# A change to a kernel

A Trainium2 kernel in raw Bass. Each change is traced through the code before it is run; then its result is given, and at the end why.

## The inputs

From the reference program:

~~~python
kernel_name = 'mk_macaron_d1_jaxref_r8_57dfd8'
~~~

The reference program's inputs, by name, type and shape:

~~~text
L0_attn_hidden_states: float32 [4, 1024, 128]
L0_attn_Wq: float32 [128, 128]
L0_attn_bq: float32 [128]
L0_attn_Wk: float32 [128, 128]
L0_attn_bk: float32 [128]
L0_attn_Wv: float32 [128, 128]
L0_attn_bv: float32 [128]
L0_attn_Wo: float32 [128, 128]
L0_attn_bo: float32 [128]
L0_ffn_gate_w: float32 [8, 128]
L0_ffn_w_gate: float32 [8, 512, 128]
L0_ffn_w_up: float32 [8, 512, 128]
L0_ffn_w_down: float32 [8, 128, 512]
~~~

## The kernel

This version passes the check below. Parts that the changes do not touch are left out, as marked.

~~~python
import numpy as np
import concourse.bass as bass
from concourse import mybir
from concourse.alu_op_type import AluOpType as ALU
from contextlib import ExitStack
F32 = mybir.dt.float32
BF16 = mybir.dt.bfloat16
I32 = mybir.dt.int32
ACT = mybir.ActivationFunctionType
AX = mybir.AxisListType
B, N, D = 4, 1024, 128
E, I = 8, 512
CAP = N // E * 2
H, HD = 16, 8
P = 128
CH = N // P
T = B * CH
IC = I // P
SH = CAP // P
HB = 2
HT = HB * CH
ROWS_H = HB * E
EPS = 1e-5
SCALE = float(HD) ** -0.5
G = 4
NQ = B * G
ROUNDS = 10
NF = 11 + ROUNDS
NIT = 4 * E
RUN = 2 * E
# ... lines 31 to 34 left out
def tables():
    place = {}
    for n in range(NF):
        place[divmod(3 + n, 4)] = ("f", 1, n)
    place[8, 0] = ("s", 0)
    for m in range(1, 5):
# ... lines 41 to 53 stand in the diff
    order += [place[at] for at in sorted(place) if at[0] >= RUN]
    side = {key: i for i, key in enumerate(order)}
    behind = {(8, 20): ("p", 0, 0), (8, 23): ("p", 0, 1), (12, 20): ("p", 1, 0), (12, 23): ("p", 1, 1),
              (14, 16): ("f", 2, 0), (14, 19): ("f", 2, 1), (14, 22): ("f", 2, 2), (14, 25): ("f", 2, 3),
              (14, 29): ("f", 2, 4)}
    ring, m = {}, 0
    for q in range(NQ):
# ... lines 61 to 67 left out
    for u, at in ((4, 22), (5, 28), (6, 36), (7, 40)):
        for i in range(4):
            window[divmod(at + i, 32)] = ("PR", u, i)
    win = {window[at]: i for i, at in enumerate(sorted(window))}
    return place, late, side, behind, ring, m, window, win
def program(nc, t, x1, out, zd, qk, vp, md, ud, dd, rd):
    ctx = ExitStack()
    with ctx:
# ... lines 76 to 79 left out
        def sem(name):
            return ctx.enter_context(nc.semaphore(name))
        place, late, side, behind, ring, RINGS, window, win = tables()
        X = sb("X", [P, T, D], F32)
# ... lines 84 to 86 left out
        Z = sb("Z", [P, HT, D], F32)
# ... lines 88 to 96 left out
        earlier = sb("earlier", [P, P], BF16)
# ... lines 98 to 135 left out
        onehot = sb("onehot", [P, HB, CH, CAP], BF16)
        row = sb("row", [P, HB * SH], F32)
        idx = [sb(f"idx{i}", [P, HB * SH], I32) for i in range(6)]
        idxo = [sb(f"idxo{i}", [P, HB * SH], I32) for i in range(6)]
        gain = [sb(f"gain{i}", [P, HB * SH], F32) for i in range(6)]
        xg = [sb(f"xg{i}", [P, HB * SH, D], F32) for i in range(2)]
        wg = [sb(f"wg{i}", [P, I], F32) for i in range(2)]
        wu = [sb(f"wu{i}", [P, I], F32) for i in range(2)]
        wd = [sb(f"wd{i}", [P, IC, D], F32) for i in range(2)]
# ... lines 145 to 147 left out
        wq = sb("wq", [P, 2, D], F32)
        wqT = sb("wqT", [P, 2, D], F32)
        wr = sb("wr", [P, 2, D], F32)
        bq = sb("bq", [P, 2], F32)
        br = sb("br", [P, 2], F32)
        wv = sb("wv", [P, D], F32)
        bvc = sb("bvc", [P, 1], F32)
        bvb = sb("bvb", [P, D], F32)
        wo = sb("wo", [P, D], F32)
        bo = sb("bo", [P, D], F32)
# ... lines 158 to 166 left out
        U = [sb(f"U{i}", [P, N], F32) for i in range(3)]
# ... lines 168 to 177 left out
        ye = Pt[:, 0, 1, :].rearrange("p (k d) -> p k d", d=D)
        ye = [ye[:, 0:4, :], ye[:, 4:8, :]]
        sg = Pt[:, 1, 0, :].rearrange("p (i n) -> p i n", i=2)
        hid = [Pt[:, 2 + i, :, :].rearrange("p a (b n) -> p (a b) n", b=2) for i in range(2)]
        pS = pb("pS", [P, 3, 512])
        pA = [pb(f"pA{i}", [P, 2, 512]) for i in range(2)]
        pO = pb("pO", [P, 512])
        pG = [pS[:, 0, :], pS[:, 1, :]]
# ... lines 186 to 191 stand in the diff
        s_x = [sem(f"x{b}") for b in range(B)]
        s_copy = sem("copy")
        s_fill = sem("fill")
        s_ve = sem("ve")
        s_sd = sem("sd")
        s_shift = sem("shift")
        s_zlo = sem("zlo")
        s_zhi = sem("zhi")
        s_zst = sem("zst")
        s_side = sem("side")
# ... lines 202 to 212 left out
        s_idx = sem("idx")
# ... lines 214 to 216 left out
        s_xt = sem("xt")
        s_gate = sem("gate")
        s_up = sem("up")
        s_silu = sem("silu")
        s_hid = sem("hid")
# ... lines 222 to 227 stand in the diff
        s_win = sem("win")
        s_winr = sem("winr")
        s_v = sem("v")
        s_vs = sem("vs")
        s_vst = sem("vst")
# ... lines 233 to 251 left out
        s_S = sem("S")
        s_exp = sem("exp")
        s_pv = sem("pv")
        s_U = sem("U")
# ... lines 256 to 265 left out
        def bank_of_use(key):
            return pA[ring[key] % 2][:, 0, :] if key in ring else sidebank
        def written(key):
            return (s_A, ring[key] + 1) if key in ring else (s_side, side[key] + 1)
        def was_read(key):
            return (s_Ar, ring[key] + 3) if key in ring else (s_room, side[key] + 1)
# ... lines 272 to 280 left out
        def batches(j):
            h = j // E % 2
            return 2 * h, 2 * h + 1
        def adds_before(j):
            return 256 * (j // RUN) + 32 * (j % E)
# ... lines 286 to 289 left out
        def _(sp):
# ... lines 291 to 294 left out
            def load_weights(j):
                if j >= 2:
                    sp.wait_ge(s_down, j - 1)
# ... lines 298 to 300 left out
                sp.dma_start(wd[p][:, :, :], t["w_down"][e].rearrange("(i p) d -> p i d", p=P)).then_inc(s_w[p], 16)
            def store_z(i):
                sp.wait_ge(s_zlo, i + 1)
                sp.wait_ge(s_zhi, i + 1)
# ... lines 305 to 320 left out
            for h in range(2):
                sp.dma_start(x1[h], t["x"][h * HB * N:(h + 1) * HB * N, :]).then_inc(s_copy, 16)
# ... lines 323 to 335 left out
            def store_values(b):
                if b < 2:
                    sp.wait_ge(*was_read(("s", 10 * b + 14)))
# ... lines 339 to 342 left out
            def load(q):
# ... lines 344 to 355 left out
                for op, dst, blocks in ((0, Qst[k], ((0, 0, 3), (3, 0, 2), (5, 0, 1))),
                                        (1, Kst[k], ((0, 0, 1), (1, 0, 1), (2, 0, 1), (3, 1, 1), (4, 1, 1), (5, 2, 1)))):
                    for r in range(2):
                        rows = qk[op][:, r].rearrange("q k (d j) n -> q (k d) (j n)", j=2)[q]
                        for block, part, n in blocks:
                            sp.dma_start(dst[64 * r + 8 * block:64 * r + 8 * (block + n), :, :].rearrange("p j n -> p (j n)"),
                                         rows[8 * part:8 * (part + n), :]).then_inc(s_ld[k], 16)
# ... lines 363 to 371 left out
            def store(q):
                k = q % 3
                sp.wait_ge(s_U, 2 * q + 3)
# ... lines 375 to 377 left out
            def load_results(b):
                end = min(G * (b + 1), NQ - 1)
                for k in range(3):
                    sp.wait_ge(s_ust[k], 16 + 128 * len(range(k, end, 3)))
                if b >= 2:
                    sp.wait_ge(*written(("p", b - 2, 1)))
                sp.dma_start(num[0:32 * (end - G * b), b % 2, :],
                             ud[b * G:end].rearrange("q h d n -> (q h d) n")).then_inc(s_nd[b % 2], 16)
                if b < B - 1:
                    sp.dma_start(dens[:, :], dd[b * G:end].rearrange("q h (s n) -> (q h s) n", n=P)).then_inc(s_nd[b % 2], 16)
# ... lines 388 to 398 left out
            def last_group(half):
                cols = slice(half * 512, (half + 1) * 512)
                sp.wait_ge(s_U, 2 * NQ + half)
                for a, kind in ((num, 0), (den, 1)):
                    for h in range(4):
                        sp.dma_start(a[96 + 8 * h:104 + 8 * h, 1, cols],
                                     U[(NQ - 1) % 3][32 * h + 8 * kind:32 * h + 8 * kind + 8, cols]).then_inc(s_nd[1 - half], 16)
            def write_out(b):
                sp.wait_ge(*was_read(("p", b, 1)))
# ... lines 408 to 410 left out
            for b in range(2):
                sp.wait_ge(s_scat[b], 256)
# ... lines 413 to 424 left out
            for b in range(2, B):
                sp.wait_ge(s_scat[b], 256)
# ... lines 427 to 438 left out
            for q in range(1, NQ):
# ... lines 440 to 442 left out
                if q + 2 < NQ:
# ... lines 444 to 447 left out
                if q + 1 < NQ:
# ... lines 449 to 465 left out
            for j in range(19, NIT):
                load_weights(j)
        @block.gpsimd
        def _(pool):
# ... lines 470 to 475 left out
            for n, (a, value) in enumerate(rows):
                GP.memset(a, value).then_inc(s_rows, 1)
                pool.wait_ge(s_rows, n + 1)
            def gather(j):
                p = j % 2
                if j % E == 0:
                    pool.wait_ge(s_zst, 32 * (j // E + 1))
                pool.wait_ge(s_idx, j + 1)
                if j >= 2:
                    pool.wait_ge(s_xtr, j - 1)
                pool.sem_inc(s_held, 1)
                for k in range(HB * SH):
                    pool.indirect_dma_start(
                        xg[p][:, k, :], None, zd[j // E % 2], bass.IndirectOffsetOnAxis(idx[j % 6][:, k:k + 1], 0)
                    ).then_inc(s_gath[p], 16)
            def scatter(j):
                acc = x1[j // E] if j < RUN else out
# ... lines 493 to 506 stand in the diff
                    ).then_inc(s_scat[batches(j)[k // SH]], 16)
            def gains(hh):
                v = vals[hh % 2][:, :, :, :].rearrange("p t e k -> p (t e) k")
                flat = lambda a: a[:, :, :].rearrange("p c r -> p (c r)")
                pool.wait_ge(s_const, 16 * 8)
# ... lines 512 to 515 left out
                GP.tensor_tensor(half[:, :, :], affc[:, :, :], halves[:, :, :], ALU.mult).then_inc(s_vals, 1)
# ... lines 517 to 532 left out
            def products(u):
                pool.wait_ge(s_winr, win["PR", u, 1] + 1)
                GP.tensor_tensor(scr[:, u % 2, :], scr[:, u % 2, :], cos[:, :], ALU.mult).then_inc(s_mul, 1)
                pool.wait_ge(s_winr, win["PR", u, 3] + 1)
                GP.tensor_tensor(scr[:, 2 + u % 2, :], scr[:, 2 + u % 2, :], sin[:, :], ALU.mult).then_inc(s_mul, 1)
            def maxima(q):
                pool.wait_ge(s_mx, q + 1)
                pool.wait_ge(s_mt, q + 1)
                GP.tensor_tensor(mparts[:, :, 0, :], mx[:, :, :], onesm[:, :, :], ALU.mult).then_inc(s_pool, 1)
# ... lines 542 to 544 left out
                GP.tensor_tensor(mparts[:, :, 1, :], mres[:, :, :], onesm[:, :, :], ALU.mult).then_inc(s_pool, 1)
                pool.wait_ge(s_pool, 3 * q + 3)
                GP.tensor_tensor(mparts[:, :, 2, :], mres[:, :, :], mparts[:, :, 1, :], ALU.subtract).then_inc(s_mp, 1)
            def add_bias(b):
                pool.wait_ge(s_zhi, B + b + 1)
# ... lines 550 to 552 left out
            def normalise(i):
                pool.wait_ge(s_shift, i + 1)
                pool.wait_ge(*turned(i - 2))
                pool.wait_ge(s_zst, 64)
                for n in range(CH):
                    r = i % B * CH + n
                    last = GP.tensor_scalar(Z[:, i % 2 * CH + n, :], X[:, r, :], mv[:, r, 0:1], rstd[:, r:r + 1],
                                            ALU.subtract, ALU.mult)
                    if n == CH // 2 - 1:
                        last.then_inc(s_zlo, 1)
                last.then_inc(s_zhi, 1)
            pool.wait_ge(s_fill, 2)
            gains(0)
            gather(0)
            gather(1)
            pool.wait_ge(s_aconst, 16 * 10)
            GP.tensor_tensor(bvb[:, :], ones[:, :], bvc[:, 0:1].to_broadcast([P, D]), ALU.mult).then_inc(s_bvb, 1)
            for it in range(RUN):
                if it + 2 < RUN:
                    gather(it + 2)
# ... lines 573 to 576 left out
            scatter(RUN - 1)
# ... lines 578 to 600 left out
            def context(b):
                pool.wait_ge(s_nd[b % 2], 32 * (b // 2 + 1))
                pool.wait_ge(s_den[b % 2], 256 * (b // 2 + 1))
                GP.tensor_tensor(num[:, b % 2, :], num[:, b % 2, :], den[:, b % 2, :], ALU.mult).then_inc(s_ctx, 1)
            for q in range(1, NQ):
# ... lines 606 to 612 left out
                if q == 13:
                    normalise(8)
                    normalise(9)
                if q == 14:
                    gains(2)
# ... lines 618 to 629 stand in the diff
            for b in range(B):
                pool.wait_ge(s_scat[b], 512)
        @block.scalar
        def _(act):
            S = nc.scalar
# ... lines 635 to 652 stand in the diff
                    act.wait_ge(*written(key))
                    S.activation(ZT[:, n * 512:(n + 1) * 512], sidebank, ACT.Copy).then_inc(s_room, 1)
                elif n == 4:
                    act.wait_ge(*was_read(key))
                    S.activation(lexp[:, :, :], lsub[:, :, :], ACT.Exp).then_inc(s_lexp, 1)
                elif n < 7:
                    act.wait_ge(*written(key))
                    S.activation(affT[:, (n - 5) * 512:(n - 4) * 512], sidebank, ACT.Copy).then_inc(s_room, 1)
# ... lines 661 to 677 left out
            def setup(m):
                key = ("s", m)
                if 1 <= m < 5:
                    act.wait_ge(*written(key))
                    S.activation(ZT[:, (m - 1) * 512:m * 512], sidebank, ACT.Copy).then_inc(s_room, 1)
                elif m >= 5 and (m - 5) % 5 == 4:
                    u = (m - 5) // 5
                    act.wait_ge(*written(key))
                    values_out(u, sidebank).then_inc(s_room, 1)
                    high(u)
            def between(it, k):
                key = place.get((it, k))
# ... lines 690 to 693 left out
                if (it, k) == (0, 0):
                    deviation(2)
                    deviation(3)
                if (it, k) == (0, 1):
                    normalise(2)
                if (it, k) == (0, 2):
                    normalise(3)
                if (it, k) == (9, 3):
                    deviation(4)
                    deviation(5)
                if (it, k) == (10, 0):
                    normalise(4)
                if (it, k) == (10, 2):
                    normalise(5)
                if (it, k) == (12, 2):
# ... lines 709 to 720 stand in the diff
                    act.wait_ge(s_up, 4 * (j - 1))
                S.activation(xt[:, j % 2, :], pT, ACT.Copy).then_inc(s_xt, 1)
            def expert(it):
                last = it + 1 in (RUN, NIT)
                for u in range(IC):
                    n = 4 * it + u
                    act.wait_ge(s_gate, n + 1)
                    if n >= 2:
                        act.wait_ge(s_hid, n - 1)
# ... lines 730 to 735 left out
                    if u == 2:
                        if not last:
                            turn_tokens(it + 1)
                        between(it, 3)
                between(it, 4)
            deviation(0)
            normalise(0, 4)
            deviation(1)
            normalise(1, 4)
# ... lines 745 to 748 left out
            turn_tokens(0)
            for it in range(RUN):
# ... lines 751 to 769 left out
            deviation(6)
            deviation(7)
            act.wait_ge(s_sd, 8)
            S.activation(warm[:, :], sd[:, 0:8], ACT.Exp)
            normalise(6)
# ... lines 775 to 806 left out
            act.nop().then_inc(s_U, 1)
            def result(q, half):
                k = q % 3
                act.wait_ge(s_pv, 16 * q + 8 * half + 12)
                act.wait_ge(s_ust[k], 128 * (q // 3) + 16)
                S.activation(U[k][:, half * 512:(half + 1) * 512], pO[:, :], ACT.Copy).then_inc(s_U, 1)
            def group(q):
                k = q % 3
                for s in range(16):
                    for j in range(2):
                        act.wait_ge(s_S, 32 * q + 2 * s + j + 1)
                        act.wait_ge(s_pv, 16 * q + s + 1)
# ... lines 819 to 825 left out
                        if 4 * s + 2 * j + 2 == TURN and q + 1 < NQ:
# ... lines 827 to 837 left out
                    if q == 12 and s == 1:
                        deviation(8)
                        deviation(9)
                        act.wait_ge(s_sd, 10)
                        S.activation(warm[:, :], sd[:, 0:8], ACT.Exp)
                    if q == 13 and s == 11:
# ... lines 844 to 854 stand in the diff
        def _(pe):
            M = nc.tensor
            done = [0]
            def open_bank(key):
                if key in ring:
# ... lines 860 to 866 left out
            def front(hh, n):
                bank, sem = open_bank(("f", hh, n))
                i = 2 * hh + (n // 2 if n < 4 else 0) + (4 if hh >= 2 else 0)
                if n < 4:
                    pe.wait_ge((s_zlo, s_zhi)[n % 2], i + 1)
                    for k in range(4):
                        last = M.transpose(bank[:, k * P:(k + 1) * P], Z[:, 4 * n + k, :], ident[:, :])
                elif n == 4:
                    pe.wait_ge(*was_read(("f", hh, 3)))
                    for k in range(HT):
                        last = M.matmul(bank[:, k * E:(k + 1) * E], ZT[:, k * P:(k + 1) * P], gate_t[:, :], start=True, stop=True)
                elif n < 7:
                    if n == 5:
                        pe.wait_ge(s_aff, hh + 1)
                    for k in range(4):
                        last = M.matmul(bank[:, k * P:(k + 1) * P], aff[:, 4 * (n - 5) + k, :, :].rearrange("p j r -> p (j r)"),
                                        ident[:, :], start=True, stop=True)
                elif n == 7:
                    pe.wait_ge(s_affc, hh + 1)
                    for k in range(4):
                        last = M.matmul(bank[32 * k:32 * k + 32, 0:P], affc[:, 2 * k:2 * k + 2, :].rearrange("p c r -> p (c r)"), ident[:, :],
                                        start=True, stop=True, tile_position=(0, 32 * k))
                elif n < 8 + ROUNDS:
                    pe.wait_ge(s_cnt, (ROUNDS + 2) * hh + n - 7)
                    last = M.matmul(bank[:, 0:1], same_try[:, :], passed[:, :], start=True, stop=True)
                elif n == 8 + ROUNDS:
                    pe.wait_ge(s_cnt, (ROUNDS + 2) * hh + ROUNDS + 1)
                    M.matmul(bank[:, 0:1], same_row[:, :], cgt[:, :], start=True, stop=True)
                    last = M.matmul(bank[:, 1:2], earlier[:, :], ceq[:, :], start=True, stop=True)
                elif n == 9 + ROUNDS:
                    pe.wait_ge(s_cnt, (ROUNDS + 2) * hh + ROUNDS + 2)
                    last = M.matmul(bank[:, 0:1], earlier[:, :], csel[:, :], start=True, stop=True)
                else:
                    pe.wait_ge(s_slotp, hh + 1)
                    last = M.matmul(bank[:, 0:P], slotp[:, :], identb[:, :], start=True, stop=True)
                last.then_inc(sem, 1)
            def project(op, w, a, bank):
                return M.matmul(bank, w[:, op, :], ZT[:, a * 512:(a + 1) * 512], start=True, stop=True)
# ... lines 905 to 910 left out
            def setup(m):
# ... lines 912 to 919 left out
                elif m < 5:
                    pe.wait_ge((s_zhi, s_zlo)[m % 2], 4 + (m - 1) // 2 + 1)
                    for k in range(4):
                        last = M.transpose(bank[:, k * P:(k + 1) * P], Z[:, 4 * (m - 1) + k, :], ident[:, :])
                else:
                    u, i = divmod(m - 5, 5)
                    if i == 0:
                        pe.wait_ge(*was_read(("s", 2 * (u // 2) + 2)))
# ... lines 928 to 932 left out
            def project_out(b, g):
                bank, sem = open_bank(("p", b, g))
                pe.wait_ge(s_ctx, b + 1 if b < 3 else b + 1 + g)
                for k in range(4):
                    last = M.matmul(bank[:, k * D:(k + 1) * D], num[:, b % 2, (4 * g + k) * P:(4 * g + k + 1) * P], wo[:, :],
                                    start=True, stop=True)
                last.then_inc(sem, 1)
            def use(key):
                if key[0] == "f":
                    front(key[1], key[2])
                elif key[0] == "s":
                    setup(key[1])
                else:
                    project_out(key[1], key[2])
            def between(it, k):
                if (it, k) in place:
                    use(place[it, k])
            def compact(j):
                if j:
                    pe.wait_ge(s_idx, j)
                if j % E == 0:
                    pe.wait_ge(s_vals, 6 * (j // E + 1))
                for b in range(HB):
                    pe.wait_ge(s_onehot, 2 * j + b + 1)
                    for s in range(SH):
                        for c in range(CH):
                            last = M.matmul(pI[:, (b * SH + s) * 5:(b * SH + s + 1) * 5],
                                            onehot[:, b, c, s * P:(s + 1) * P], vals[j // E % 2][:, c * HB + b, j % E, :],
                                            start=(c == 0), stop=(c == CH - 1))
                last.then_inc(s_comp, 1)
            def turn_tokens(j):
                pe.wait_ge(s_gath[j % 2], 64 * (j // 2 + 1))
                if j:
                    pe.wait_ge(s_xt, j)
                for k in range(4):
                    last = M.transpose(pT[:, k * P:(k + 1) * P], xg[j % 2][:, k, :], ident[:, :])
                last.then_inc(s_xtr, 1)
            def gate_up(it, u):
                p, n = it % 2, 4 * it + u
                if u == 0:
                    pe.wait_ge(s_xt, it + 1)
                    pe.wait_ge(s_w[p], 48 * (it // 2 + 1))
                if n >= 2:
                    pe.wait_ge(s_hid, n - 1)
                M.matmul(pG[u % 2], wg[p][:, u * P:(u + 1) * P], xt[:, p, :], start=True, stop=True).then_inc(s_gate, 1)
                M.matmul(pU[u % 2], wu[p][:, u * P:(u + 1) * P], xt[:, p, :], start=True, stop=True).then_inc(s_up, 1)
            def down(j, ks):
                p = j % 2
                if ks[0] == 0:
                    pe.wait_ge(s_hid, 4 * j + 4)
                    if j:
                        pe.wait_ge(s_ye, j)
                for k in ks:
                    for i in range(IC):
                        last = M.matmul(pY[:, k * D:(k + 1) * D], hid[p][:, i, k * P:(k + 1) * P], wd[p][:, i, :],
# ... lines 988 to 1004 stand in the diff
                if not last:
                    turn_tokens(it + 1)
# ... lines 1007 to 1016 stand in the diff
            pe.wait_ge(s_const, 16 * 8)
            for n in range(8, NF):
                front(0, n)
            compact(0)
            compact(1)
            turn_tokens(0)
            for it in range(RUN):
                expert(it)
            def piece(q, a):
                k, j, c, half = q % 3, a // 16, (a // 2) % 8, a % 2
                pe.wait_ge(s_Ar, ring[q, a] + 1)
                for r in range(2):
                    last = M.matmul(pA[ring[q, a] % 2][:, r, :], Qst[k][64 * r:64 * r + 48, j, c * P:(c + 1) * P],
                                    Kst[k][64 * r:64 * r + 48, j, half * 512:(half + 1) * 512], start=True, stop=True)
                last.then_inc(s_A, 1)
                if (q, a) in behind:
                    use(behind[q, a])
            def turn_maxima(q, bank):
                pe.wait_ge(s_mp, q)
                return M.transpose(pS[0:96, bank, 0:64].bitcast(BF16), mparts[:, :, :, :].rearrange("p h t c -> p (h t c)"),
                                   identb[:, :])
            def window_use(key):
# ... lines 1039 to 1042 left out
                if key[0] == "T":
                    g = key[1]
                    pe.wait_ge((s_zlo, s_zhi)[g % 2], 7 + g // 2)
                    for k in range(4):
                        last = M.transpose(bank[:, k * P:(k + 1) * P], Z[:, 4 * g + k, :], ident[:, :])
# ... lines 1048 to 1065 left out
            pe.wait_ge(s_hid, 4 * RUN)
            pe.wait_ge(s_idx, RUN)
            pe.wait_ge(s_xt, RUN)
            pe.wait_ge(s_ye, RUN)
            pe.wait_ge(*was_read(("s", 24)))
# ... lines 1071 to 1082 left out
            pe.nop().then_inc(s_pv, 4)
            def values(q, s, a):
                k = q % 3
                if a == 0:
                    pe.wait_ge(s_exp, 64 * q + 4 * s + 6)
                    if s % 8 == 0:
                        pe.wait_ge(s_U, 2 * q + s // 8 + 1)
                cols = slice(256 * a, 256 * a + 256)
                for h in range(4):
                    last = M.matmul(pO[32 * h:32 * h + 16, cols], Vst[k][:, s % 8, h, :],
# ... lines 1093 to 1095 left out
                if a:
                    last.then_inc(s_pv, 1)
            def group(q):
                k = q % 3
                pe.wait_ge(s_mrow[k], 32 * (q // 3) + 32)
                ahead = [(q + 1, a) for a in range(EARLY, 32)] if q + 1 < NQ else []
                if q + 2 < NQ:
                    ahead += [(q + 2, a) for a in range(EARLY)]
                for s in range(16):
# ... lines 1105 to 1107 left out
                    for j in range(2):
                        n = 4 * s + 2 * j
                        pe.wait_ge(s_exp, 64 * q + (n + 2 if n == TURN else n + 1))
                        for r in range(2):
                            last = M.matmul(pS[:, bank_of(k, n + r), :], Kst[k][64 * r:64 * r + ROWS, j, (s % 8) * P:(s % 8 + 1) * P],
                                            Qst[k][64 * r:64 * r + ROWS, j, (s // 8) * 512:(s // 8 + 1) * 512], start=True, stop=True)
                        last.then_inc(s_S, 1)
                        if n + 2 == TURN and q + 1 < NQ:
                            pe.wait_ge(s_exp, 64 * q + TURN)
                            turn_maxima(q + 2, (65 * k + TURN) % 3).then_inc(s_mt, 1)
                        for item in items[j:j + 1]:
                            piece(*item)
                        if s >= 2:
                            values(q, s - 2, j)
                        elif q:
# ... lines 1123 to 1142 stand in the diff
        def _(dve):
            V = nc.vector
            chain = [0]
            def mark(ins):
                chain[0] += 1
# ... lines 1148 to 1151 left out
            def moments(i):
                if i < B:
                    dve.wait_ge(s_x[i], 16)
                elif i < 2 * B:
                    dve.wait_ge(s_x[i % B], 32)
                else:
                    dve.wait_ge(*was_read(("p", i % B, 1)))
                ts = range(i % B * CH, (i % B + 1) * CH)
                for n in ts:
                    last = V.bn_stats(stats[:, n % CH, :], X[:, n, :])
                link(last)
                for n in ts:
                    last = V.bn_aggr(mv[:, n, :], stats[:, n % CH, :])
                link(last)
                V.tensor_scalar(veps[:, tiles(i)], mv[:, tiles(i), 1], EPS, None, ALU.add).then_inc(s_ve, 1)
            def scale_and_shift(i):
                dve.wait_ge(s_sd, i + 1)
                link(V.reciprocal(rstd[:, tiles(i)], sd[:, tiles(i)]))
                V.scalar_tensor_tensor(shift[:, tiles(i)], mv[:, tiles(i), 0], -1.0, rstd[:, tiles(i)], ALU.mult, ALU.mult).then_inc(s_shift, 1)
# ... lines 1171 to 1179 left out
            def front(hh, n):
# ... lines 1181 to 1196 left out
                elif n == 7:
                    V.tensor_copy(affE[:, :], bank[:, 0:P]).then_inc(signal_read(key), 1)
                    dve.wait_ge(s_const, 16 * 8)
                    dve.wait_ge(*was_read(key))
                    compare(0, digits[:, 0:1])
                elif n < 8 + ROUNDS:
                    r = n - 8
                    V.tensor_scalar(step[:, :], bank[:, 0:1], float(1 << (3 * (ROUNDS - 1 - r))), None, ALU.mult).then_inc(signal_read(key), 1)
                    dve.wait_ge(*was_read(key))
# ... lines 1206 to 1208 left out
                    else:
                        link(V.tensor_tensor(thr[:, :], thr[:, :], step[:, :], ALU.bitwise_or))
                        at = thr[:, :].bitcast(F32)
                        V.tensor_scalar(gt[:, :], affE[:, :], at, None, ALU.is_gt, ALU.add, accum_out=cgt[:, :])
                        V.tensor_scalar(eq[:, :], affE[:, :], at, None, ALU.is_equal, ALU.add, accum_out=ceq[:, :]).then_inc(s_cnt, 1)
                elif n == 8 + ROUNDS:
                    V.tensor_scalar(need[:, :], bank[:, 0:1], -1.0, float(CAP), ALU.mult, ALU.add)
                    V.tensor_copy(eqoff[:, :], bank[:, 1:2]).then_inc(signal_read(key), 1)
                    dve.wait_ge(*was_read(key))
                    link(V.tensor_tensor_scan(eqrank[:, :], ones[:, :], eq[:, :], eqoff[:, :], ALU.mult, ALU.add))
                    link(V.scalar_tensor_tensor(seleq[:, :], eqrank[:, :], need[:, :], eq[:, :], ALU.is_le, ALU.mult))
                    V.scalar_tensor_tensor(sel[:, :], gt[:, :], 1.0, seleq[:, :], ALU.mult, ALU.add,
                                           accum_out=csel[:, :]).then_inc(s_cnt, 1)
                elif n == 9 + ROUNDS:
                    V.tensor_copy(seloff[:, :], bank[:, 0:1]).then_inc(signal_read(key), 1)
                    dve.wait_ge(*was_read(key))
                    link(V.tensor_tensor_scan(rank[:, :], ones[:, :], sel[:, :], seloff[:, :], ALU.mult, ALU.add))
                    V.tensor_tensor(slotp[:, :], rank[:, :], sel[:, :], ALU.mult).then_inc(s_slotp, 1)
                else:
                    V.tensor_scalar(slotT[hh % 2][:, :, :].rearrange("p t e -> p (t e)"), bank[:, 0:P], -1.0, None,
                                    ALU.add).then_inc(signal_read(key), 1)
                    dve.wait_ge(*was_read(key))
            def affinities(hh):
# ... lines 1232 to 1235 left out
                for b in range(HB):
                    ts = slice(b * CH, (b + 1) * CH)
                    last = V.tensor_tensor(aff[:, :, :, b * E:(b + 1) * E],
                                           lexp[:, ts, :].unsqueeze(2).to_broadcast([P, CH, 8, E]),
                                           lrec[:, ts].unsqueeze(2).unsqueeze(3).to_broadcast([P, CH, 8, E]), ALU.mult)
                last.then_inc(s_aff, 1)
                for b in range(HB):
                    ts = slice(b * CH, (b + 1) * CH)
                    last = V.tensor_tensor(affc[:, :, b * E:(b + 1) * E], lexp[:, ts, :],
                                           lrec[:, ts].unsqueeze(2).to_broadcast([P, CH, E]), ALU.mult)
                last.then_inc(s_affc, 1)
            def onehots(j, quarter):
                b, e = quarter // 2, j % E
                for c in range(4 * (quarter % 2), 4 * (quarter % 2) + 4):
                    last = V.tensor_scalar(onehot[:, b, c, :], slots[:, :], slotT[j // E % 2][:, c * HB + b, e:e + 1], None,
                                           ALU.is_equal)
                if quarter % 2:
                    last.then_inc(s_onehot, 1)
            def pick(j):
                r = j % 6
                dve.wait_ge(s_comp, j + 1)
                if j >= 6:
                    for b in batches(j - 6):
                        dve.wait_ge(s_scat[b], adds_before(j - 6) + 32)
                picked = pI[:, 0:5 * HB * SH].rearrange("p (k f) -> p k f", f=5)
                V.reduce_sum(gain[r][:, :], picked[:, :, 2:5], AX.X)
                V.reduce_sum(row[:, :], picked[:, :, 0:2], AX.X).then_inc(s_row, 1)
                dve.wait_ge(s_row, j + 1)
                V.tensor_copy(idx[r][:, :], row[:, :]).then_inc(s_idx, 1)
                if j >= NIT - E:
                    V.tensor_scalar(idxo[r][:, :], row[:, :], float(HB * N), None, ALU.add)
            def outputs(j):
                dve.wait_ge(s_down, j + 1)
                if j >= 2:
                    for b in batches(j - 2):
                        dve.wait_ge(s_scat[b], adds_before(j - 2) + 32)
# ... lines 1272 to 1277 stand in the diff
                dve.wait_ge(s_up, n + 1)
                if u == 0 and it >= 2:
                    dve.wait_ge(s_down, it - 1)
                V.tensor_tensor(hid[it % 2][:, u, :], sg[:, u % 2, :], pU[u % 2], ALU.mult).then_inc(s_hid, 1)
            def setup(m):
                key = ("s", m)
                if m == 0:
                    dve.wait_ge(*written(key))
                    V.tensor_copy(wr[:, :, :].rearrange("p o d -> p (o d)"), sidebank[:, 0:2 * D])
                    V.tensor_copy(br[:, :], sidebank[:, 256:258])
                    V.tensor_tensor(bo[:, :], bo[:, :], sidebank[:, 384:512], ALU.add).then_inc(s_room, 1)
                    dve.wait_ge(*was_read(key))
# ... lines 1290 to 1292 left out
                u, i = divmod(m - 5, 5)
# ... lines 1294 to 1301 left out
                V.scalar_tensor_tensor(scr[:, 2 * (i // 2) + u % 2, cols], sidebank, bias[:, op:op + 1], angle[:, cols],
                                       ALU.add, ALU.mult).then_inc(s_room, 1)
                if i == 3:
                    dve.wait_ge(*was_read(key))
# ... lines 1306 to 1323 left out
            def context(b, half):
                cols = slice(half * 512, (half + 1) * 512)
                V.tensor_tensor(num[:, b % 2, cols], num[:, b % 2, cols], den[:, b % 2, cols], ALU.mult).then_inc(s_ctx, 1)
            def use(key):
                if key[0] == "f":
                    front(key[1], key[2])
                elif key[0] == "s":
                    setup(key[1])
                else:
                    add_to_x(key[1], key[2])
            def between(it, k):
                key = place.get((it, k))
                if key:
                    use(key)
                if (it, k) == (0, 1):
                    scale_and_shift(2)
                    scale_and_shift(3)
                if (it, k) == (9, 2):
                    moments(4)
                    moments(5)
                if (it, k) == (9, 4):
                    scale_and_shift(4)
                    scale_and_shift(5)
                if (it, k) == (12, 1):
                    rest(0)
                if (it, k) == (12, 3):
                    lowest(0)
                if (it, k) == (13, 2):
# ... lines 1352 to 1359 stand in the diff
                    if k == 2:
                        dve.wait_ge(s_nd[0], 192)
                    invert(3, 2 * k)
# ... lines 1363 to 1372 stand in the diff
                quarters = it + 3 < end and it + 3 not in (8, 24)
                hidden(it, 0)
                between(it, 0)
                if not first and it + 2 < end and it + 2 not in (8, 24):
                    onehots(it + 2, 3)
                hidden(it, 1)
# ... lines 1379 to 1402 stand in the diff
            def all_onehots(j):
                for quarter in range(4):
                    onehots(j, quarter)
            def first_experts(j):
                for n in (j, j + 1):
                    all_onehots(n)
                    pick(n)
                all_onehots(j + 2)
            moments(0)
            scale_and_shift(0)
            for n in range(4):
                last = V.tensor_scalar(Z[:, n, :], X[:, n, :], mv[:, n, 0:1], rstd[:, n:n + 1], ALU.subtract, ALU.mult)
            last.then_inc(s_zlo, 1)
            moments(1)
            scale_and_shift(1)
            for n in range(CH, CH + 4):
                last = V.tensor_scalar(Z[:, n, :], X[:, n, :], mv[:, n, 0:1], rstd[:, n:n + 1], ALU.subtract, ALU.mult)
            last.then_inc(s_zlo, 1)
            dve.wait_ge(s_fill, 2)
            for n in range(NF):
                front(0, n)
            first_experts(0)
            moments(2)
# ... lines 1426 to 1432 stand in the diff
                V.reduce_max(mx2[:, k, 2 * j:2 * j + 2, c, half], pA[ring[q, a] % 2][:, :, :], AX.X).then_inc(s_Ar, 1)
            def largest(q):
                dve.wait_ge(s_Ar, ring[q, 31] + 3)
                dve.wait_ge(s_mt, q + 1)
                V.tensor_tensor(mx[:, :, :], mx2[:, q % 3, :, :, 0], mx2[:, q % 3, :, :, 1], ALU.max).then_inc(s_mx, 1)
            def among(q, a):
                if (q, a) in behind:
                    use(behind[q, a])
                if (q, a) == (0, 12):
                    moments(6)
                if (q, a) == (0, 13):
                    moments(7)
                if (q, a) == (0, 16):
                    scale_and_shift(6)
                    scale_and_shift(7)
                at = {(0, 30): 4, (1, 3): 5, (1, 13): 6, (1, 18): 7}.get((q, a))
                if at:
                    dve.wait_ge(s_mul, 2 * (at - 3))
                    add_products(at)
# ... lines 1452 to 1458 left out
                if (q, a) == (9, 2):
                    moments(8)
                if (q, a) == (13, 2):
                    moments(9)
                if (q, a) == (13, 20):
                    scale_and_shift(8)
                    scale_and_shift(9)
                if (q, a) == (15, 6):
                    affinities(2)
            dve.nop().then_inc(s_Ar, 2)
            for q in range(NQ):
                for a in range(32):
                    piece(q, a)
# ... lines 1472 to 1484 stand in the diff
    row, eighth = p % ROWS_H, p // ROWS_H
    same = row[:, None] == row[None, :]
    token = np.zeros((P, CH, HB, E, 5), np.float32)
    token[..., 0] = p[:, None, None, None]
    token[..., 1] = (np.arange(CH) * P)[None, :, None, None] + (np.arange(HB) * N)[None, None, :, None]
# ... lines 1490 to 1497 left out
    first = p[p // 2 % 2 == 0]
    turn[first + 2, first] = -1.0
    turn[first, first + 2] = 1.0
# ... lines 1501 to 1515 left out
def kernel(**inputs):
# ... lines 1517 to 1519 left out
    arrays = {
        "x": inputs["L0_attn_hidden_states"].reshape(B * N, D),
# ... lines 1522 to 1529 left out
        "bv": inputs["L0_attn_bv"].reshape(D, 1),
# ... lines 1531 to 1545 left out
~~~

## The check

Each version is built for the chip and then run in the instruction-level simulator with its race detector on. The run must end, and the outputs must be finite and agree with the reference within bounds. A version can fail by a data race, a semaphore race, a deadlock, NaN or inf, wrong values, a read of memory that it has not written, or a refusal by the build. The simulator fills memory that was never written with NaN and refuses most reads of bytes that still belong to an earlier tile.

## Change 1, to the kernel above

~~~diff
--- before.py
+++ after.py
@@ -41,13 +41,14 @@
         place[10, m] = ("s", m)
     for m in range(5, 25):
         place[divmod(39 + m, 4)] = ("s", m)
-    place[16, 2], place[16, 3] = ("f", 3, 0), ("f", 3, 1)
-    place[17, 0], place[17, 1] = ("p", 3, 0), ("p", 3, 1)
-    for n in range(2, NF):
-        place[divmod(70 + n, 4)] = ("f", 3, n)
+    place[16, 4], place[17, 0] = ("p", 3, 0), ("p", 3, 1)
+    for n in range(NF):
+        place[divmod(89 + n, 5)] = ("f", 3, n)
     late = {}
-    for i, key in enumerate([("p", 2, 0), ("p", 2, 1)] + [("f", 2, n) for n in range(5, NF)]):
-        late[32 * (NQ - 2) + 20 + 2 * i] = key
+    for n, at in zip(range(5, NF), (20, 21, 23) + tuple(range(26, 47, 2)) + (49, 52)):
+        late[32 * (NQ - 2) + at] = ("f", 2, n)
+    late[32 * (NQ - 2) + 54] = ("p", 2, 0)
+    late[32 * (NQ - 2) + 63] = ("p", 2, 1)
     order = [("f", 0, n) for n in range(NF)]
     order += [place[at] for at in sorted(place) if at[0] < RUN]
     order += [late[at] for at in sorted(late)]
@@ -186,6 +187,7 @@
         pU = [pS[:, 2, :], pO[:, :]]
         pI, pT = pA[0][:, 0, :], pA[0][:, 1, :]
         sidebank, pY = pA[1][:, 0, :], pA[1][:, 1, :]
+        last_bank = [pY, pT, pI, sidebank]
         s_early = sem("early")
         s_const = sem("const")
         s_aconst = sem("aconst")
@@ -222,6 +224,8 @@
         s_down = sem("down")
         s_held = sem("held")
         s_ye = sem("ye")
+        s_part = sem("part")
+        s_scaled = sem("scaled")
         s_scat = [sem(f"scat{b}") for b in range(B)]
         s_bvb = sem("bvb")
         s_wr = sem("wr")
@@ -493,14 +497,19 @@
                 rows = idxo if j >= NIT - E else idx
                 if j == 0:
                     pool.wait_ge(s_copy, 32)
-                pool.wait_ge(s_ye, j + 1)
+                if j % RUN < RUN - 1:
+                    pool.wait_ge(s_ye, j + 1)
                 for b in batches(j):
                     if j >= RUN and j % E == 0:
                         pool.wait_ge(s_out[b], 16)
                     if adds_before(j):
                         pool.wait_ge(s_scat[b], adds_before(j))
-                pool.sem_inc(s_held, 1)
+                if j % RUN < RUN - 1:
+                    pool.sem_inc(s_held, 1)
                 for k in range(HB * SH):
+                    if j % RUN == RUN - 1:
+                        pool.wait_ge(*((s_scaled, 3 * (j // RUN) + k + 1) if k < 3 else (s_ye, j + 1)))
+                        pool.sem_inc(s_held, 1)
                     pool.indirect_dma_start(
                         acc, bass.IndirectOffsetOnAxis(rows[j % 6][:, k:k + 1], 0),
                         ye[j % 2][:, k, :], None, compute_op=ALU.add
@@ -618,12 +627,10 @@
             gather(RUN)
             gather(RUN + 1)
             for it in range(RUN, NIT):
-                if it + 2 < NIT and it != 22:
+                if it + 2 < NIT:
                     gather(it + 2)
                 if it > RUN:
                     scatter(it - 1)
-                if it == 22:
-                    gather(it + 2)
                 if it == 19:
                     gains(3)
             scatter(NIT - 1)
@@ -635,18 +642,19 @@
             def deviation(i):
                 act.wait_ge(s_ve, i + 1)
                 S.activation(sd[:, tiles(i)], veps[:, tiles(i)], ACT.Sqrt).then_inc(s_sd, 1)
-            def normalise(i, first=0):
+            def normalise(i, first=0, end=CH):
                 act.wait_ge(s_shift, i + 1)
-                if i >= 2:
+                if i >= 2 and not first:
                     act.wait_ge(*turned(i - 2))
                     if i in (2, 3, 4, 5, 10, 11):
                         act.wait_ge(s_zst, 32 * min(i // 2, 3))
-                for n in range(first, CH):
+                for n in range(first, end):
                     r = i % B * CH + n
                     last = S.activation(Z[:, i % 2 * CH + n, :], X[:, r, :], ACT.Identity, bias=shift[:, r:r + 1], scale=rstd[:, r:r + 1])
                     if n == CH // 2 - 1:
                         last.then_inc(s_zlo, 1)
-                last.then_inc(s_zhi, 1)
+                if end == CH:
+                    last.then_inc(s_zhi, 1)
             def front(hh, n):
                 key = ("f", hh, n)
                 if n < 4:
@@ -709,12 +717,17 @@
                     middle(0)
                 if (it, k) == (13, 3):
                     middle(1)
-                if (it, k) == (16, 1):
-                    normalise(10)
-                if (it, k) == (17, 2):
+                if (it, k) == (17, 1):
+                    deviation(10)
                     deviation(11)
                 if (it, k) == (17, 3):
-                    normalise(11)
+                    normalise(10, 0, 4)
+                if (it, k) == (17, 4):
+                    normalise(10, 4)
+                if (it, k) == (18, 0):
+                    normalise(11, 0, 4)
+                if (it, k) == (18, 1):
+                    normalise(11, 4)
             def turn_tokens(j):
                 act.wait_ge(s_xtr, j + 1)
                 if j >= 2:
@@ -844,11 +857,11 @@
                         front(2, 4)
             for q in range(NQ):
                 group(q)
+            act.wait_ge(s_pv, 16 * NQ + 1)
+            turn_tokens(RUN)
             result(NQ - 1, 1)
-            deviation(10)
-            act.wait_ge(s_sd, 11)
+            act.wait_ge(s_sd, 10)
             S.activation(warm[:, :], sd[:, 0:8], ACT.Silu)
-            turn_tokens(RUN)
             for it in range(RUN, NIT):
                 expert(it)
         @block.tensor
@@ -988,17 +1001,29 @@
                                         start=(i == 0), stop=(i == IC - 1))
                 if ks[-1] == 3:
                     last.then_inc(s_down, 1)
+            def last_down(j):
+                p = j % 2
+                pe.wait_ge(s_ye, j)
+                for i in range(IC):
+                    pe.wait_ge(s_hid, 4 * j + i + 1)
+                    for k in range(4):
+                        last = M.matmul(last_bank[k][:, 0:D], hid[p][:, i, k * P:(k + 1) * P], wd[p][:, i, :],
+                                        start=(i == 0), stop=(i == IC - 1))
+                        if i == IC - 1:
+                            last.then_inc(s_part if k < 3 else s_down, 1)
             def expert(it):
                 first, last = it in (0, RUN), it + 1 in (RUN, NIT)
                 gate_up(it, 0)
                 between(it, 0)
+                if it == RUN:
+                    pe.wait_ge(s_U, 2 * NQ + 1)
                 gate_up(it, 1)
                 if not first:
                     down(it - 1, (0, 1))
                 between(it, 1)
                 if not first:
                     down(it - 1, (2, 3))
-                if it % RUN < RUN - 2 and it != 22:
+                if it % RUN < RUN - 2:
                     compact(it + 2)
                 between(it, 2)
                 gate_up(it, 2)
@@ -1007,10 +1032,8 @@
                 between(it, 3)
                 gate_up(it, 3)
                 between(it, 4)
-                if it == 22:
-                    compact(it + 2)
                 if last:
-                    down(it, (0, 1, 2, 3))
+                    last_down(it)
             pe.wait_ge(s_early, 16 * 2)
             for n in range(8):
                 front(0, n)
@@ -1123,20 +1146,21 @@
                             values(q - 1, 14 + s, j)
                         at = 32 * q + 2 * s + j
                         if at in late:
-                            if late[at] == ("p", 2, 0):
+                            if late[at] == ("f", 2, 5):
                                 pe.wait_ge(s_Ar, RINGS + 2)
                             use(late[at])
-                        if at == 32 * NQ - 4:
+                        if at == 32 * (NQ - 2) + 57:
                             compact(RUN)
+                        if at == 32 * (NQ - 2) + 61:
+                            compact(RUN + 1)
             for q in range(NQ):
                 group(q)
             for s in (14, 15):
                 for a in range(2):
                     values(NQ - 1, s, a)
-            compact(RUN + 1)
-            turn_tokens(RUN)
+                if s == 14:
+                    turn_tokens(RUN)
             pe.wait_ge(s_exp, 64 * NQ + 2)
-            pe.wait_ge(s_U, 2 * NQ + 1)
             for it in range(RUN, NIT):
                 expert(it)
         @block.vector
@@ -1272,6 +1296,13 @@
                 for k in range(HB * SH):
                     last = V.tensor_scalar(ye[j % 2][:, k, :], pY[:, k * D:(k + 1) * D], gain[j % 6][:, k:k + 1], None, ALU.mult)
                 last.then_inc(s_ye, 1)
+            def last_outputs(j):
+                for b in batches(j - 2):
+                    dve.wait_ge(s_scat[b], adds_before(j - 2) + 32)
+                for k in range(HB * SH):
+                    dve.wait_ge(*((s_part, 3 * (j // RUN) + k + 1) if k < 3 else (s_down, j + 1)))
+                    V.tensor_scalar(ye[j % 2][:, k, :], last_bank[k][:, 0:D], gain[j % 6][:, k:k + 1], None,
+                                    ALU.mult).then_inc(s_scaled if k < 3 else s_ye, 1)
             def hidden(it, u):
                 n = 4 * it + u
                 dve.wait_ge(s_silu, n + 1)
@@ -1352,8 +1383,6 @@
                     rest(1)
                 if (it, k) == (14, 0):
                     lowest(1)
-                if (it, k) == (16, 0):
-                    scale_and_shift(10)
                 if it == 16 and k < 4:
                     if k == 0:
                         dve.wait_ge(s_nd[1], 32 + 208 + 128)
@@ -1363,10 +1392,13 @@
                     link(invert(3, 2 * k + 1))
                     if k % 2:
                         context(3, k // 2)
-                if (it, k) == (17, 1):
+                if (it, k) == (17, 0):
                     moments(11)
                 if (it, k) == (17, 2):
+                    scale_and_shift(10)
                     scale_and_shift(11)
+                if (it, k) == (21, 4):
+                    all_onehots(24)
             def expert(it):
                 end = RUN if it < RUN else NIT
                 first = it in (0, RUN)
@@ -1379,24 +1411,18 @@
                 between(it, 1)
                 if not first:
                     outputs(it - 1)
-                if it + 2 < end and it != 22:
+                if it + 2 < end:
                     pick(it + 2)
                     if quarters:
                         onehots(it + 3, 0)
                 between(it, 2)
-                if it == 22:
-                    all_onehots(24)
                 hidden(it, 2)
-                if quarters and it != 22:
+                if quarters:
                     onehots(it + 3, 1)
                 between(it, 3)
                 if it == 5:
                     all_onehots(8)
                 hidden(it, 3)
-                if it == 22:
-                    pick(24)
-                    onehots(25, 0)
-                    onehots(25, 1)
                 if quarters:
                     onehots(it + 3, 2)
                 between(it, 4)
@@ -1426,7 +1452,7 @@
             moments(3)
             for it in range(RUN):
                 expert(it)
-            outputs(RUN - 1)
+            last_outputs(RUN - 1)
             def piece(q, a):
                 k, j, c, half = q % 3, a // 16, (a // 2) % 8, a % 2
                 dve.wait_ge(s_A, ring[q, a] + 1)
@@ -1472,13 +1498,19 @@
                     among(q, a)
                 largest(q)
             for at in sorted(late):
-                use(late[at])
-                if late[at] == ("p", 2, 1):
-                    moments(10)
-            first_experts(RUN)
+                if late[at][0] == "f":
+                    use(late[at])
+            all_onehots(RUN)
+            pick(RUN)
+            use(("p", 2, 0))
+            all_onehots(RUN + 1)
+            pick(RUN + 1)
+            use(("p", 2, 1))
+            moments(10)
+            all_onehots(RUN + 2)
             for it in range(RUN, NIT):
                 expert(it)
-            outputs(NIT - 1)
+            last_outputs(NIT - 1)
 def constants():
     bf = mybir.dt.np(BF16)
     p = np.arange(P)
~~~

### Trace

Step 1, the hunks in order.
- `tables()`: ("p",3,*) moves to (16,4) and (17,0); ("f",3,n) moves to `divmod(89 + n, 5)`; `late` slots move, with ("p",2,0) at 54 and ("p",2,1) at 63.
- New list `last_bank = [pY, pT, pI, sidebank]`, which covers all four banks of pA[1] and pA[0].
- New semaphores s_part and s_scaled.
- scatter: for j = 15 and 31 one wait and one s_held increment per k.
- Pool loop: the special case for it == 22 goes.
- ACT: normalise gains `end`; deviation(10) and (11) and the normalise calls move to it 17 and 18; turn_tokens(RUN) moves ahead of the last result.
- PE: new `last_down(j)` replaces `down(it, (0, 1, 2, 3))`; the s_U wait moves into expert(16); compact(24) goes back to its normal place; compact(RUN) and compact(RUN + 1) move into the late slots; turn_tokens(RUN) moves between s = 14 and s = 15.
- DVE: new `last_outputs`; moments(10), moments(11) and scale_and_shift(10) move; the order after the attention loop changes.

Step 2, the tables. n = 0 gives 89 = (17,4) and n = 20 gives 109 = (21,4). ("p",3,0) and ("p",3,1) come first, at (16,4) and (17,0). No two keys share a place. In `late`, range(5, 21) has 16 keys, and the offsets are 3 + 11 + 2 = 16. The guard on RINGS + 2 now tests ("f",2,5), which is the first late key at offset 20. This closes.

Step 3, the late slots against DVE order. PE order: f keys to 52, p(2,0) at 54, compact(16) at 57, compact(17) at 61, p(2,1) at 63. DVE order: the f keys, onehots(16), pick(16), p(2,0), onehots(17), pick(17), p(2,1). compact(17) waits `s_idx` ≥ 17, which pick(16) raises; p(2,1) needs the bank read of p(2,0), which precedes pick(17) on DVE. No cycle shows.

Step 4, the end of attention. s_pv starts at 4 and rises once per s, so 16·16 + 1 = 257 comes when s = 12 of the last group is done. PE runs turn_tokens(16) after s = 14 and needs no result(15,1) for it. ACT's turn_tokens waits s_xtr 17 and then copies pT. result(15,1) waits 240 + 8 + 12 = 260, which s = 15 supplies. s_U is 1 + 32 = 33 after it, and `pe.wait_ge(s_U, 2 * NQ + 1)` asks for 33 before gate_up(16,1), the first writer of pU[1] = pO. gate_up(16,0) writes pS banks 0 and 2, behind `s_exp` ≥ 64·NQ + 2. It closes.

Step 5, moments and normalise. moments(11) on DVE at (17,0) follows add_to_x for ("p",3,1) in the same `between`, since `use(key)` comes first. ACT's deviations at (17,1) need s_ve 12; scale_and_shift(10) at (17,2) needs s_sd 11; normalise(10) at (17,3) needs s_shift 11. Each wait is fed by an earlier place. `turned` is left out, so nothing further is claimed.

Step 6, expert 24. slotT is written at (21,4), then all_onehots(24) follows in the same `between`. pick(23), earlier in expert 21, waited s_comp 24, so compact(23) had read the onehot buffer. pick(24) comes in expert 22 and gather(24) waits s_idx 25. This is sound.

Step 7, the split scatter. For j = 15 the waits are s_scaled 1, 2, 3, then s_ye 16; for j = 31 they are 4, 5, 6, then 32. `last_outputs` increments s_scaled for k < 3 and s_ye once at k = 3, so the counts agree. s_part: 3 at j = 15, 6 at j = 31; s_down is incremented once for k = 3. Agreed.

Step 8, the four banks of last_down at j = 15. Each needs its previous reader finished before the i = 0 matmul. The waits are `pe.wait_ge(s_ye, j)` = 15 and `pe.wait_ge(s_hid, 4 * j + i + 1)` = 61 for i = 0.
- pY: outputs(14) raises s_ye to 15. Closed.
- pT: ACT's copy for tokens 15 raises s_xt to 16, and gate_up(15,0) waited it. Closed.
- pI: pick(15) stands in DVE's expert 13, ahead of hidden(15,0) on the same queue; pick(15)'s reads feed s_row and s_idx, and s_hid 61 follows. Closed.
- sidebank: who uses it last? `place[divmod(39 + m, 4)] = ("s", m)` with m = 24 gives 63, that is (15,3). It needs a step of its own.

Step 9, sidebank at (15,3). PE, in order: gate_up(15,2), between(15,3), which writes ("s",24), gate_up(15,3), between(15,4), which has no key, then last_down(15).
The reader of ("s",24) is ACT: (24 − 5) % 5 = 4, so `values_out(u, sidebank).then_inc(s_room, 1)`, in between(15,3), after ACT's work for u = 2.
Is there a PE wait between that read and last_down's write of sidebank at k = 3, i = 0?
gate_up(15,3) has n = 63 and waits s_hid ≥ 62, raised by hidden(15,1). That depends on the silu of n = 61, before ACT's read. s_ye 15 comes from outputs(14), between hidden(15,1) and hidden(15,2) on DVE. s_hid 61 is met already.
None of these depends on ACT's between(15,3). Only a later value could: the silu of n = 63 follows the read on ACT, and s_hid 64 follows that, but it is asked at i = 3, after k = 3 of i = 0 has been issued.

Step 10, could another line order it? `open_bank` guards the opening for a key, and last_down does not call it. The wait `pe.wait_ge(*was_read(("s", 24)))` stands after the expert loop, behind last_down(15). The body of values_out and DVE's part for m = 24 are left out, but a DVE wait there could delay only hidden(15,3), not the counts 61 and 62. So PE writes pA[1][:, 0, 0:128] with start=True while ACT may still be reading that bank.
The Trainium skill's PSUM page says that TensorE writing while ScalarE reads one bank and quadrant raises a collision, and that the hardware does not arbitrate. The overlap is likely in time too: PE has only two matmuls of gate_up(15,3) and three small ones between the s24 write and the overwrite, with no wait on the reader.

Step 11, j = 31. The last sidebank key is ("f",3,20) at (21,4), read by DVE ten experts before. The fault is in the first run only.

Step 12, weighing. The waits of the pipeline, late slots and counts hold where printed. The one fault is the unordered pair in sidebank: PE's last_down(15) at i = 0, k = 3 against ACT's read of ("s",24). It is unordered on every schedule, so the race detector is expected to report it, ahead of any wrong value v of batch 1 could show at the output.

Verdict before the run: it fails with a data race (chance of passing: 5 in 100).

### Result

The version failed with a data race.

~~~text
PsumBankConflict: PSUM bank conflict (core 0): Activation READ(pA1) and the earlier PE WRITE(pA1) both use PSUM bank 5, partitions 0-31, and nothing orders them: the earlier instruction is PE instruction #1120 and engine Activation is only synchronized with PE instructions through #1110.
Prior Instruction I-6736 :  PE Matmult out=[dt.float32@pA1_set:[[1024, 128], [1, 128]]] in=[dt.float32@wd1_set+128:[[512, 128], [1, 128]], dt.float32@Pt_set+7040:[[8192, 128], [1, 128]]] start_tensor_calc=False stop_tensor_calc=False tile_size=(128, 128) tile_position=(0, 0) 
Current Instruction I-2669 : ACT Activation wait:S[side]>=67 out=[dt.float32@pair_set+256:[[2048, 128], [16, 16], [1, 8]]] in=[dt.float32@pA1_set:[[1024, 128], [128, 4], [1, 32]], 0, 1, 0] func=ActivationFunctionType.Copy 
~~~

## Trying a fix

Steps 8 to 10 found it. Bank 5 of `pA1` is sidebank; `S[side]>=67` is ACT's wait for ("s", 24), likely PE #1110. PE #1120 reads `wd1` at 128 and `Pt` at 7040: i = 1, k = 3 of `last_down(15)`. PE must wait for that read.

~~~diff
--- before.py
+++ after.py
@@ -1005,4 +1005,5 @@
                 p = j % 2
                 pe.wait_ge(s_ye, j)
+                pe.wait_ge(*was_read(("s", 24)))
                 for i in range(IC):
                     pe.wait_ge(s_hid, 4 * j + i + 1)
~~~

The wait asks s_room for 67, which ACT's copy of ("s", 24) completes, so every sidebank write of `last_down(15)` follows that read. PE has already issued the transfer's producer and all of `gate_up(15, 3)`, so no cycle arises. At j = 31 the count is long met, and s_ye covers DVE's later read. The main risk is a second fault, hidden so far, in the reordered attention tail or the split scatter. Chance of passing: 84 in 100.

The patched version passed the check.

The pass confirms that PE waiting for ACT's read of ("s", 24) removes the conflict, and that no second fault shows in this check; the patched version was not run on a chip. The patch cures the fault. It gives up some overlap: the wait stands before the loop, so the i = 0 matmuls to pY, pT and pI are held too, though only the one to sidebank needs it. At j = 31 it adds nothing.

## Why change 1 failed

The deciding rule is in the Trainium skill's PSUM page: two engines on one bank and quadrant at once collide, without arbitration. A chip could therefore raise the error or misread, and an early overwrite also loses the values. Before the change, `down(it, (0, 1, 2, 3))` wrote only pY, and `pe.wait_ge(*was_read(("s", 24)))` after the loop guarded the later use of sidebank.

The trace in hindsight. Steps 9 and 10 decided it and hold. Step 10 followed the i = 0 write; the message names the i = 1 write of the same loop, which the s_hid reasoning of step 9 covers too. The body of values_out was left out, and the message settles that ACT reads pA1 behind s_side; the 21 + 21 + 25 keys of `order` up to `("s", 24)` give the count of 67. Step 5 left `turned` open; the failing run says nothing of it, and the patched version passed with those lines unchanged.

To carry over. When a change spreads matmul output over PSUM banks that other phases borrow, find for each bank the last access by each other engine, and the wait on PE that orders the first new write after it, directly or through a chain. A wait on a semaphore raised through a different chain of engines counts only if the awaited value comes after that access.
